# A change to a kernel

A Trainium2 kernel in Tile for eight cores. Each change is traced through the code before it is run; then its result is given, and at the end why.

## The inputs

From the reference program:

~~~python
kernel_name = 'mk_prb_d1_jaxref_r8_76b629'
~~~

The reference program's inputs, by name, type and shape, before any split over the cores:

~~~text
L0_attn_x: bfloat16 [16, 256, 128]
L0_attn_Wq: bfloat16 [128, 128]
L0_attn_bq: bfloat16 [128]
L0_attn_Wk: bfloat16 [128, 128]
L0_attn_bk: bfloat16 [128]
L0_attn_Wv: bfloat16 [128, 128]
L0_attn_bv: bfloat16 [128]
L0_attn_Wo: bfloat16 [128, 128]
L0_attn_bo: bfloat16 [128]
L0_attn_rel_emb: bfloat16 [32, 16]
L0_ffn_router_weight: bfloat16 [8, 128]
L0_ffn_router_bias: bfloat16 [8]
L0_ffn_gate_up_proj: bfloat16 [8, 512, 128]
L0_ffn_gate_up_proj_bias: bfloat16 [8, 512]
L0_ffn_down_proj: bfloat16 [8, 128, 256]
L0_ffn_down_proj_bias: bfloat16 [8, 128]
~~~

## The kernel

This version passes the check below.

~~~python
import math
from contextlib import ExitStack
import ml_dtypes
import numpy as np
import concourse.bass as bass
from concourse import mybir
from concourse.dve_ops import TENSOR_ADD_SAT
from concourse.libnrt import (
    TRN2_NUM_CORES_PER_NODE,
    PhysicalAddress,
    get_dma_mask_from_physical,
    logical_to_physical_core_id,
)
ACT = mybir.ActivationFunctionType
ALU = mybir.AluOpType
AX = mybir.AxisListType
F32 = mybir.dt.float32
BF = mybir.dt.bfloat16
H, HD, D, N, T = 16, 8, 128, 256, 512
E, I = 8, 256
SCALE = HD ** -0.5
ALPHA, LIMIT = 1.702, 7.0
SILU_CAP = ALPHA * LIMIT / (1.0 + math.exp(-ALPHA * LIMIT))
NEG = -1e30
EPS = 1e-5
LIFT = 75.0
NCORES = 8
NODE = TRN2_NUM_CORES_PER_NODE
def input_shard_spec():
    return {"L0_attn_x": (("core_a", "core_b", "hbm"), None, None)}
def _one_hot():
    n = np.arange(N)
    large = 16 + (
        np.log(np.maximum(n, 1).astype(np.float32) / 16) / math.log(128 / 16) * 16
    ).astype(np.int32)
    bucket = np.where(n < 16, n, np.minimum(large, 31))
    table = np.zeros((32, 384), np.float32)
    table[bucket, n + 127] = 1.0
    return table.astype(ml_dtypes.bfloat16)
def _constants():
    c = np.zeros((128, 524), np.float32)
    c[:, 0:128] = np.eye(128)
    c[:, 128:256] = np.eye(128)[:, ::-1]
    for r in range(128):
        h = r // 8
        c[r, 256 + 128 * (h // 8) + 64 + h % 8] = -1.0
    for r in range(64):
        c[r, 512 + r // 8] = 1.0
    for i in range(8):
        c[64 + i, 512 + i] = 1.0
        c[64 + i, 522:524] = 1.0
    return c.astype(ml_dtypes.bfloat16)
def _arms(arm):
    rank = arm.logical % NCORES
    base = arm.logical - rank
    phys = [
        logical_to_physical_core_id(base + r, arm.node_id_4, trn_type="TRN2")
        for r in range(NCORES)
    ]
    masks = [0] + [get_dma_mask_from_physical(phys[r], phys[0]) for r in range(1, NCORES)]
    return rank, phys, masks
def kernel(tc, ins, outs):
    nc = tc.nc
    pe, act, dve, pool = (
        mybir.EngineType.PE, mybir.EngineType.Activation, mybir.EngineType.DVE, mybir.EngineType.Pool,
    )
    x = ins["L0_attn_x"]
    xf = x[:, :, :].flatten_outer_dims()
    out = outs[0]
    gu = ins["L0_ffn_gate_up_proj"][:, :, :].flatten_outer_dims()
    dn = ins["L0_ffn_down_proj"][:, :, :].flatten_outer_dims()
    const_d = nc.inline_tensor(_constants(), name="constants")
    onehot_d = nc.inline_tensor(_one_hot(), name="rel_onehot")
    tz = nc.dram_tensor("rel_rows", [H, 384], BF)
    cd = nc.dram_tensor("combine_rows", [E, T], BF)
    def row(ap):
        return ap[:].rearrange("(o d) -> o d", o=1)
    with (
        tc.sbuf_pool(name="sb", bufs=1) as sb,
        tc.sbuf_pool(name="work", bufs=3) as wk,
        tc.psum_pool(name="psF", bufs=2) as psF,
        tc.psum_pool(name="psO", bufs=1) as psO,
        tc.psum_pool(name="psY", bufs=1) as psY,
        ExitStack() as late,
        tc.manual_schedule(engines={pe, act, dve, pool}),
    ):
        st = sb.tile([64, 128], BF, name="st")
        nc.vector.memset(st[:], 0.0)
        eps = sb.tile([128, 1], F32, name="eps")
        nc.vector.memset(eps[:], EPS)
        xt = sb.tile([128, 4, 128], BF, name="xt")
        nc.sync.dma_start(out=xt[:], in_=xf.rearrange("(p t) d -> p t d", t=4))
        con = sb.tile([128, 524], BF, name="con")
        nc.scalar.dma_start(out=con[:], in_=const_d[:, :])
        rel = sb.tile([32, H], BF, name="rel")
        nc.gpsimd.dma_start(out=rel[:], in_=ins["L0_attn_rel_emb"][:, :])
        oneh = sb.tile([32, 384], BF, name="oneh")
        nc.gpsimd.dma_start(out=oneh[:], in_=onehot_d[:, :])
        wst = sb.tile([128, 4, 128], BF, name="wst")
        nc.sync.dma_start(out=wst[:, 0, :], in_=ins["L0_attn_Wq"][:, :])
        nc.sync.dma_start(out=wst[:, 1, :], in_=ins["L0_attn_Wk"][:, :])
        nc.sync.dma_start(out=st[41:42, :], in_=row(ins["L0_attn_bq"]))
        nc.sync.dma_start(out=st[42:43, :], in_=row(ins["L0_attn_bk"]))
        warm = sb.tile([128, 1], F32, name="warm")
        nc.scalar.activation(warm[:], eps[:], ACT.Sqrt)
        nc.scalar.dma_start(out=wst[:, 2, :], in_=ins["L0_attn_Wv"][:, :])
        nc.gpsimd.dma_start(
            out=st[0:32, :],
            in_=ins["L0_ffn_gate_up_proj_bias"][:, :].rearrange("e (t p) -> (e t) p", p=128),
        )
        nc.gpsimd.dma_start(out=st[32:40, :], in_=ins["L0_ffn_router_weight"][:, :])
        nc.gpsimd.dma_start(out=st[40:41, :], in_=row(ins["L0_attn_bv"]))
        rb = sb.tile([128, E], BF, name="rb")
        nc.gpsimd.dma_start(out=rb[:], in_=row(ins["L0_ffn_router_bias"]).broadcast_to([128, E]))
        nc.scalar.dma_start(out=wst[:, 3, :], in_=ins["L0_attn_Wo"][:, :])
        db = sb.tile([E, 128], BF, name="db")
        nc.sync.dma_start(out=db[:], in_=ins["L0_ffn_down_proj_bias"][:, :])
        bo = sb.tile([1, 128], BF, name="bo")
        nc.sync.dma_start(out=bo[:], in_=row(ins["L0_attn_bo"]))
        guT = sb.tile([128, E * 2 * I], BF, name="guT")
        for i in range(4):
            nc.sync.dma_start_transpose(
                out=guT[:, i * 1024:(i + 1) * 1024], in_=gu[i * 1024:(i + 1) * 1024, :]
            )
        ident, flip = con[:, 0:128], con[:, 128:256]
        ones = sb.tile([1, 128], BF, name="ones")
        nc.vector.memset(ones[:], 1.0)
        zero = sb.tile([128, 1], BF, name="zero")
        nc.vector.memset(zero[:], 0.0)
        wp = sb.tile([128, 2, 2, 128], BF, name="wp")
        nc.vector.memset(wp[:], 0.0)
        va = sb.tile([128, 4, H, HD + 1], BF, name="va")
        nc.vector.memset(va[:, :, :, HD], 1.0)
        tsb = sb.tile([H, 384], BF, name="tsb")
        nc.vector.memset(tsb[:, 0:127], NEG)
        qT = sb.tile([128, 2, T], BF, name="qT")
        nc.vector.memset(qT[64:128], 0.0)
        stats = sb.tile([128, 4, 6], F32, name="stats")
        mv = sb.tile([128, 4, 2], F32, name="mv")
        for t in range(4):
            nc.vector.bn_stats(stats[:, t, :], xt[:, t, :])
        for t in range(4):
            nc.vector.bn_aggr(mv[:, t, :], stats[:, t, :])
        rstd = sb.tile([128, 4], F32, name="rstd")
        nc.scalar.activation(rstd[:], mv[:, :, 1], ACT.Sqrt, bias=eps[:])
        pt = psF.tile([H, 384], F32, name="pt", tag="F")
        nc.tensor.matmul(pt[:], lhsT=rel[:], rhs=oneh[:], start=True, stop=True)
        tmx = sb.tile([H, 2], F32, name="tmx")
        nc.vector.tensor_reduce(tmx[:, 0:1], pt[:, 127:383], axis=AX.X, op=ALU.max)
        nc.vector.tensor_scalar(tmx[:, 1:2], tmx[:, 0:1], -SCALE, None, op0=ALU.mult)
        nc.scalar.activation(tsb[:, 127:384], pt[:, 127:384], ACT.Identity, bias=tmx[:, 1:2], scale=SCALE)
        nc.scalar.activation(warm[:], eps[:], ACT.Exp)
        nc.gpsimd.dma_start(out=tz[:, :], in_=tsb[:])
        bt = sb.tile([128, H, 256], BF, name="bt")
        for h0, h1 in ((0, 2), (2, 8), (8, 16)):
            src = bass.AP(tensor=tz, offset=384 * h0, ap=[[1, 128], [384, h1 - h0], [1, 256]])
            nc.gpsimd.dma_start(out=bt[:, h0:h1, :], in_=src)
        nc.vector.reciprocal(rstd[:], rstd[:])
        xn = sb.tile([128, 4, 128], BF, name="xn")
        for t in range(4):
            nc.vector.tensor_scalar(
                xn[:, t, :], xt[:, t, :], mv[:, t, 0:1], rstd[:, t:t + 1], op0=ALU.subtract, op1=ALU.mult
            )
        wT = sb.tile([128, 4, 128], BF, name="wT")
        early = ExitStack()
        psP = early.enter_context(tc.psum_pool(name="psP", bufs=1))
        pw = psP.tile([128, 4, 128], BF, name="pw")
        pst = psO.tile([128, 2, 64], BF, name="pst", tag="O")
        for w in range(2):
            nc.tensor.transpose(pw[:, w, :], wst[:, w, :], ident)
        nc.vector.tensor_copy(wT[:, 0:2, :], pw[:, 0:2, :])
        nc.vector.tensor_copy(wp[:, :, :, 0:64], pw[:, 0:2, :].rearrange("p w (a c) -> p w a c", a=2))
        xnT = sb.tile([128, T], BF, name="xnT")
        px = psF.tile([128, T], BF, name="px", tag="F")
        for t in range(4):
            nc.tensor.transpose(px[:, t * 128:(t + 1) * 128], xn[:, t, :], ident)
        def tokens(b):
            nc.vector.tensor_copy(
                xnT[:, b * N:(b + 1) * N].rearrange("d (p t) -> d t p", t=4),
                px[:].rearrange("d (t p) -> d t p", t=4)[:, :, 64 * b:64 * b + 64],
            )
        tokens(0)
        nc.tensor.transpose(pst[:, 0, :], st[:], con[0:64, 0:64])
        nc.tensor.transpose(pst[0:64, 1, :], st[:, 64:128], con[0:64, 0:64])
        cols = sb.tile([128, 43], F32, name="cols")
        nc.vector.tensor_copy(cols[:], pst[:, 0, 0:43])
        mask = sb.tile([128, 12], F32, name="mask")
        nc.vector.tensor_copy(mask[:], con[:, 512:524])
        nc.vector.tensor_copy(mask[0:64, 8:12:2], pst[0:64, 0, 41:43])
        nc.vector.tensor_copy(mask[0:64, 9:12:2], pst[0:64, 1, 41:43])
        colb = sb.tile([128, 9], BF, name="colb")
        nc.vector.tensor_copy(colb[:], pst[:, 0, 32:41])
        tokens(1)
        qk = sb.tile([128, 2, T], BF, name="qk")
        kT = sb.tile([128, 2, T], BF, name="kT")
        km = sb.tile([128, 8, 2, T], BF, name="km")
        half = [slice(0, N), slice(N, T)]
        def packed(b):
            pqk = psF.tile([128, 2, N], F32, name="pqk", tag="F")
            for w in (1, 0):
                nc.tensor.matmul(pqk[:, w, :], lhsT=wT[:, w, :], rhs=xnT[:, half[b]], start=True, stop=True)
            for w in (1, 0):
                nc.scalar.activation(qk[:, w, half[b]], pqk[:, w, :], ACT.Identity, bias=cols[:, 41 + w:42 + w])
        def project(w, a, dst):
            nc.tensor.matmul(dst, lhsT=wp[:, w, a, :], rhs=xnT[:], start=True, stop=True)
        def project_out(w, a, src):
            r = 64 + 64 * w
            nc.scalar.activation(
                (qT, kT)[w][0:r, a, :], src[0:r], ACT.Identity, bias=mask[0:r, 8 + 2 * w + a:9 + 2 * w + a]
            )
        packed(0)
        pk0 = psP.tile([128, 512], F32, name="pk0")
        pq0 = psP.tile([128, 512], F32, name="pq0")
        project(1, 0, pk0[:])
        project(0, 0, pq0[:])
        project_out(1, 0, pk0[:])
        project_out(0, 0, pq0[:])
        for w in range(2, 4):
            nc.tensor.transpose(pw[:, w, :], wst[:, w, :], ident)
        pr = psF.tile([128, 4, E], F32, name="pr", tag="F")
        for t in range(4):
            nc.tensor.matmul(pr[:, t, :], lhsT=xnT[:, t * 128:(t + 1) * 128], rhs=colb[:, 0:8], start=True, stop=True)
        lg = sb.tile([128, 4, E], F32, name="lg")
        top = sb.tile([128, 4, 8], F32, name="top")
        sel = sb.tile([128, 4, E], F32, name="sel")
        le = sb.tile([128, 4, E], F32, name="le")
        ee = sb.tile([128, 4, E], F32, name="ee")
        es = sb.tile([128, 4], F32, name="es")
        cmb = sb.tile([128, 4, E], BF, name="cmb")
        kx = sb.tile([128, 2, T], BF, name="kx")
        pk = sb.tile([128, 2, T], BF, name="pk")
        top1 = sb.tile([128, T], BF, name="top1")
        def scan(j, b):
            op, init = ((ALU.max, NEG), (ALU.min, -NEG))[j]
            nc.vector.tensor_tensor_scan(
                kx[:, j, half[b]], zero[:].broadcast_to([128, N]), qk[:, 1, half[b]], init, op0=ALU.add, op1=op
            )
        def ends(b):
            c = half[b]
            nc.vector.tensor_tensor(pk[:, :, c], kx[:, :, c], qk[:, 0:1, c].broadcast_to([128, 2, N]), op=ALU.mult)
        def larger(b):
            c = half[b]
            nc.vector.tensor_tensor(top1[:, c], pk[:, 0, c], pk[:, 1, c], op=ALU.max)
        shifts = {}
        def shift_in(b, tiles):
            psh = psF.tile([128, 2, N], F32, name="psh", tag="F")
            for a in tiles:
                nc.tensor.matmul(
                    psh[:, a, :], lhsT=con[:, 256 + 128 * a:384 + 128 * a], rhs=top1[:, half[b]], start=True, stop=True
                )
            shifts[b] = psh
        def shift_out(b, tiles):
            psh = shifts[b]
            c = slice(tiles[0], tiles[-1] + 1)
            nc.scalar.activation(qT[64:72, c, half[b]], psh[64:72, c], ACT.Copy, bias=LIFT)
        def one_head(eng, i, a, b):
            c = half[b]
            if eng is nc.vector:
                eng.tensor_scalar(km[:, i, a, c], kT[:, a, c], mask[:, i:i + 1], None, op0=ALU.mult)
            else:
                eng.tensor_tensor(km[:, i, a, c], kT[:, a, c], mask[:, i:i + 1].broadcast_to([128, N]), op=ALU.mult)
        scan(0, 0)
        nc.vector.tensor_copy(wT[:, 2:4, :], pw[:, 2:4, :])
        pk1 = psP.tile([128, 512], F32, name="pk1")
        pq1 = psY.tile([128, 512], F32, name="pq1", tag="Y")
        project(1, 1, pk1[:])
        project(0, 1, pq1[:])
        project_out(1, 1, pk1[:])
        project_out(0, 1, pq1[:])
        pv = psO.tile([128, 4, 128], F32, name="pv", tag="O")
        for t in range(4):
            nc.tensor.matmul(pv[:, t, :], lhsT=xnT[:, t * 128:(t + 1) * 128], rhs=wT[:, 2, :], start=True, stop=True)
        early.close()
        psS = late.enter_context(tc.psum_pool(name="psS", bufs=2, reuse_waits="tile"))
        ss = []
        for i in range(8):
            one_head(nc.gpsimd, i, 1, 0)
        scan(1, 0)
        one_head(nc.vector, 0, 0, 0)
        ends(0)
        one_head(nc.vector, 1, 0, 0)
        larger(0)
        nc.vector.tensor_tensor(lg[:], pr[:], rb[:].unsqueeze(1).broadcast_to([128, 4, E]), op=ALU.add)
        one_head(nc.vector, 2, 0, 0)
        for t in range(4):
            nc.vector.max(top[:, t, :], lg[:, t, :])
        def biases(step):
            s = psS.tile([128, 2, 512], F32, name="s", tag="S")
            for j in range(2):
                h = 2 * (step % 8) + j
                nc.tensor.matmul(s[:, j, 0:256], lhsT=flip, rhs=bt[:, h, :], start=True, stop=False)
                nc.tensor.matmul(s[:, j, 256:384], lhsT=flip, rhs=bt[:, h, 0:128], start=False, stop=False)
            ss.append(s)
        def products(step):
            s, q0 = ss[step], step // 8 * N
            for j in range(2):
                h = 2 * (step % 8) + j
                a, i = h // 8, h % 8
                nc.tensor.matmul(
                    s[:, j, 0:256], lhsT=km[:, i, a, q0:q0 + 128], rhs=qT[:, a, q0:q0 + N], start=False, stop=False
                )
                nc.tensor.matmul(
                    s[:, j, 256:384], lhsT=km[:, i, a, q0 + 128:q0 + N], rhs=qT[:, a, q0 + 128:q0 + N],
                    start=False, stop=True,
                )
        biases(0)
        shift_in(0, (0,))
        shift_out(0, (0,))
        nc.vector.tensor_tensor(le[:], lg[:], top[:, :, 0:1].broadcast_to([128, 4, E]), op=ALU.subtract)
        nc.vector.tensor_tensor(sel[:], lg[:], top[:, :, 3:4].broadcast_to([128, 4, E]), op=ALU.is_ge)
        products(0)
        nc.scalar.activation(ee[:], le[:], ACT.Exp)
        one_head(nc.vector, 3, 0, 0)
        nc.vector.tensor_copy(va[:, :, :, 0:HD], pv[:].rearrange("p t (h e) -> p t h e", h=H))
        nc.vector.tensor_tensor(ee[:], ee[:], sel[:], op=ALU.mult)
        one_head(nc.vector, 4, 0, 0)
        nc.vector.reduce_sum(es[:], ee[:], axis=AX.X)
        one_head(nc.vector, 5, 0, 0)
        nc.vector.reciprocal(es[:], es[:])
        one_head(nc.vector, 6, 0, 0)
        nc.vector.tensor_tensor(cmb[:], ee[:], es[:].unsqueeze(2).broadcast_to([128, 4, E]), op=ALU.mult)
        one_head(nc.vector, 7, 0, 0)
        biases(1)
        products(1)
        pc = psF.tile([E, T], BF, name="pc", tag="F")
        for t in range(4):
            nc.tensor.transpose(pc[:, t * 128:(t + 1) * 128], cmb[:, t, :], ident)
        cS = sb.tile([E, T], BF, name="cS")
        nc.vector.tensor_scalar(cS[:], pc[:], 1.0 / ALPHA, None, op0=ALU.mult)
        nc.sync.dma_start(out=cd[:, :], in_=cS[:])
        cb = sb.tile([128, E, T], BF, name="cb")
        for j in range(2):
            nc.sync.dma_start(
                out=cb[:, 4 * j:4 * j + 4, :],
                in_=bass.AP(tensor=cd, offset=4 * j * T, ap=[[0, 128], [T, 4], [1, T]]),
            )
        dnT = sb.tile([128, 2, E * 128], BF, name="dnT")
        nc.sync.dma_start_transpose(out=dnT[:], in_=dn)
        cT = sb.tile([E, T], BF, name="cT")
        nc.vector.tensor_copy(cT[:], pc[:])
        for i in range(8):
            one_head(nc.gpsimd, i, 1, 1)
        u1 = sb.tile([128, 16, T], BF, name="u1")
        sg = sb.tile([128, 16, T], BF, name="sg")
        gb = sb.tile([128, 32], F32, name="gb")
        ub = sb.tile([128, 32], F32, name="ub")
        nc.vector.tensor_scalar(ub[:], cols[:, 0:32], 1.0, None, op0=ALU.add)
        nc.vector.tensor_scalar(gb[:], cols[:, 0:32], ALPHA, None, op0=ALU.mult)
        ups = [(e, i) for e in range(E) for i in range(2)]
        def up(step):
            e, i = ups[step]
            pu = psF.tile([128, T], F32, name="pu", tag="F")
            col = e * 2 * I + I + i * 128
            nc.tensor.matmul(pu[:], lhsT=guT[:, col:col + 128], rhs=xnT[:], start=True, stop=True)
            jc = e * 4 + 2 + i
            nc.vector.custom_op(
                TENSOR_ADD_SAT, out=u1[:, step, :], in0=pu[:],
                in1=ub[:, jc:jc + 1].broadcast_to([128, T]), s0=LIMIT + 1.0, s1=1.0 - LIMIT,
            )
            nc.gpsimd.tensor_tensor(u1[:, step, :], u1[:, step, :], cb[:, ups[step][0], :], op=ALU.mult)
        def gates(pair):
            pg = psS.tile([128, 2, 512], F32, name="pg", tag="S")
            for k in range(2):
                e, i = ups[2 * pair + k]
                col = e * 2 * I + i * 128
                nc.tensor.matmul(pg[:, k, :], lhsT=guT[:, col:col + 128], rhs=xnT[:], start=True, stop=True)
            for k in range(2):
                e, i = ups[2 * pair + k]
                jc = e * 4 + i
                nc.scalar.activation(
                    sg[:, 2 * pair + k, :], pg[:, k, :], ACT.Silu, bias=gb[:, jc:jc + 1], scale=ALPHA
                )
        oT = sb.tile([128, T], BF, name="oT")
        ll = sb.tile([128, 2, 2, H], F32, name="ll")
        y = None
        for step in range(16):
            b, hp = step // 8, step % 8
            p = wk.tile([128, 2, 384], BF, name="p", tag="P")
            nc.scalar.activation(p[:], ss[step][:, :, 0:384], ACT.Exp)
            if step == 0:
                shift_in(0, (1,))
                shift_out(0, (1,))
            if step == 1:
                packed(1)
            if step == 4:
                shift_out(1, (0, 1))
            if hp == 0:
                o = psO.tile([128, 2, H, HD + 1], F32, name="o", tag="O")
            if step == 3:
                shift_in(1, (0, 1))
            if step >= 2:
                up(step - 2)
            for j in range(2):
                h = 2 * hp + j
                v0, v1 = va[:, 2 * b, h, :], va[:, 2 * b + 1, h, :]
                nc.tensor.matmul(o[:, 0, h, :], lhsT=p[:, j, 0:128], rhs=v0, start=True, stop=True)
                nc.tensor.matmul(o[:, 1, h, :], lhsT=p[:, j, 128:256], rhs=v0, start=True, stop=False)
                nc.tensor.matmul(o[:, 1, h, :], lhsT=p[:, j, 256:384], rhs=v1, start=False, stop=True)
            if step + 2 < 16:
                biases(step + 2)
                products(step + 2)
            if step == 1:
                scan(0, 1)
                scan(1, 1)
                ends(1)
                larger(1)
                pb = psF.tile([1, 128], F32, name="pb", tag="F")
                nc.tensor.matmul(pb[:], lhsT=colb[:, 8:9], rhs=wT[:, 3, :], start=True, stop=True)
                brow = sb.tile([1, 128], BF, name="brow")
                nc.vector.tensor_tensor(brow[:], pb[:], bo[:], op=ALU.add)
            if step == 2:
                y = psY.tile([128, 4, 128], F32, name="y", tag="Y")
                nc.tensor.matmul(
                    y[:].rearrange("p t d -> p (t d)"), lhsT=ident, rhs=xt[:].rearrange("p t d -> p (t d)"),
                    start=True, stop=False,
                )
                for t in range(4):
                    nc.tensor.matmul(y[:, t, :], lhsT=cT[:, t:T:4], rhs=db[:], start=False, stop=False)
                for t in range(4):
                    nc.tensor.matmul(y[:, t, :], lhsT=ones[:], rhs=brow[:], start=False, stop=False)
            if 2 <= step < 6:
                for i in range(2 * step - 4, 2 * step - 2):
                    one_head(nc.vector, i, 0, 1)
            if hp == 7:
                nc.vector.tensor_scalar(ll[:, b], o[:, :, :, HD], 1e-30, None, op0=ALU.max)
                rl = wk.tile([128, 2, H], F32, name="rl", tag="rl")
                nc.vector.reciprocal(rl[:], ll[:, b])
                on = wk.tile([128, 2, H, HD], BF, name="on", tag="on")
                nc.vector.tensor_tensor(
                    on[:], o[:, :, :, 0:HD], rl[:].unsqueeze(3).broadcast_to([128, 2, H, HD]), op=ALU.mult
                )
                if b == 1:
                    up(14)
                    up(15)
                    gates(0)
                    gates(1)
                po = psF.tile([128, N], BF, name="po", tag="F")
                for t in range(2):
                    nc.tensor.transpose(po[:, t * 128:(t + 1) * 128], on[:, t, :, :].rearrange("p h e -> p (h e)"), ident)
                nc.vector.tensor_copy(oT[:, half[b]], po[:])
        def cap(step):
            nc.vector.tensor_scalar(sg[:, step, :], sg[:, step, :], SILU_CAP, None, op0=ALU.min)
        def down(step):
            e, i = ups[step]
            ac = wk.tile([128, T], BF, name="ac", tag="ac")
            nc.vector.tensor_tensor(ac[:], sg[:, step, :], u1[:, step, :], op=ALU.mult)
            for t in range(4):
                nc.tensor.matmul(
                    y[:, t, :], lhsT=ac[:, t:T:4], rhs=dnT[:, i, e * 128:(e + 1) * 128],
                    start=False, stop=(step == 15 and t == 3),
                )
        cap(0)
        for t in range(4):
            nc.tensor.matmul(y[:, t, :], lhsT=oT[:, t:T:4], rhs=wT[:, 3, :], start=False, stop=False)
        for step in range(16):
            if step % 2 == 0 and step // 2 + 2 < 8:
                gates(step // 2 + 2)
            if step < 15:
                cap(step + 1)
            down(step)
        every = sb.tile([128, NCORES, 4, 128], BF, name="every")
        mine = sb.tile([128, 4, 128], BF, name="mine")
        nc.gpsimd.memset(every[:], 0.0)
        nc.vector.tensor_copy(mine[:, 0:2], y[:, 0:2])
        nc.scalar.copy(mine[:, 2:4], y[:, 2:4])
        with tc.collective(replica_groups=[list(range(NCORES))], shared_outs=[every[:]], sems=1) as cc:
            (recv,) = cc.sems
            for arm in tc.SwitchCoreId([mybir.EngineType.Pool], n=4 * NODE):
                rank, phys, masks = _arms(arm)
                if rank:
                    to = PhysicalAddress.from_phys(phys[0])
                    cc.remote_dma(
                        every[:, rank], mine[:], remote_sem=recv, pid=to.pnc, routing_id=to.rid,
                        dma_engine_mask=masks[rank],
                    )
                else:
                    cc.wait_entry_barrier(synchronizes=[every[:]])
                    cc.wait_inc(recv, sum(bin(k).count("1") for k in masks), acquire=[every[:]])
        of = out[:, :, :].flatten_outer_dims().rearrange("(r p t) d -> p r t d", p=128, t=4)
        nc.scalar.dma_start(out=of[:, 0], in_=mine[:])
        nc.sync.dma_start(out=of[:, 1:NCORES], in_=every[:, 1:NCORES])
~~~

## The check

Each version is built for the chip and then run in the instruction-level simulator with its race detector on. The run must end, and the outputs must be finite and agree with the reference within bounds. A version can fail by a data race, a semaphore race, a deadlock, NaN or inf, wrong values, a read of memory that it has not written, or a refusal by the build. The simulator fills memory that was never written with NaN and refuses most reads of bytes that still belong to an earlier tile. Tile gives a tile its slot at its first write; tiles of one tag take their slots in the order in which the code first writes them, while other ready work may be reordered; a deadlock over slots is found when the kernel is built. The race detector takes semaphore waits and drains, with what follows from them, as order. Queue order serves between TensorE's matmuls and transposes, except in the row-tile case below; on another engine it does not order a compute instruction's write after an earlier compute instruction's read, whatever the distance. It also counts as data races, when nothing orders them, two engines on one PSUM bank and 32-partition quadrant, reads included; two matmuls from different row tiles of one tiling mode into one bank and quadrant; and two Pool instructions in which different Q7 cores both read or both write the same 16 partitions, the cores being counted from each operand's start partition. A wait on an engine's compute instruction covers its earlier compute instructions. Most reads of SBUF or PSUM bytes last written under another tensor's name are refused, padding included.

## Change 1, to the kernel above

~~~diff
--- before.py
+++ after.py
@@ -38,7 +38,7 @@
     table[bucket, n + 127] = 1.0
     return table.astype(ml_dtypes.bfloat16)
 def _constants():
-    c = np.zeros((128, 524), np.float32)
+    c = np.zeros((128, 780), np.float32)
     c[:, 0:128] = np.eye(128)
     c[:, 128:256] = np.eye(128)[:, ::-1]
     for r in range(128):
@@ -49,6 +49,8 @@
     for i in range(8):
         c[64 + i, 512 + i] = 1.0
         c[64 + i, 522:524] = 1.0
+    for h in range(16):
+        c[h, 524 + 128 * (h // 8) + 64 + h % 8] = 1.0
     return c.astype(ml_dtypes.bfloat16)
 def _arms(arm):
     rank = arm.logical % NCORES
@@ -90,12 +92,12 @@
         nc.vector.memset(eps[:], EPS)
         xt = sb.tile([128, 4, 128], BF, name="xt")
         nc.sync.dma_start(out=xt[:], in_=xf.rearrange("(p t) d -> p t d", t=4))
-        con = sb.tile([128, 524], BF, name="con")
+        rel = sb.tile([32, H], BF, name="rel")
+        nc.scalar.dma_start(out=rel[:], in_=ins["L0_attn_rel_emb"][:, :])
+        oneh = sb.tile([32, 384], BF, name="oneh")
+        nc.scalar.dma_start(out=oneh[:], in_=onehot_d[:, :])
+        con = sb.tile([128, 780], BF, name="con")
         nc.scalar.dma_start(out=con[:], in_=const_d[:, :])
-        rel = sb.tile([32, H], BF, name="rel")
-        nc.gpsimd.dma_start(out=rel[:], in_=ins["L0_attn_rel_emb"][:, :])
-        oneh = sb.tile([32, 384], BF, name="oneh")
-        nc.gpsimd.dma_start(out=oneh[:], in_=onehot_d[:, :])
         wst = sb.tile([128, 4, 128], BF, name="wst")
         nc.sync.dma_start(out=wst[:, 0, :], in_=ins["L0_attn_Wq"][:, :])
         nc.sync.dma_start(out=wst[:, 1, :], in_=ins["L0_attn_Wk"][:, :])
@@ -135,6 +137,10 @@
         nc.vector.memset(tsb[:, 0:127], NEG)
         qT = sb.tile([128, 2, T], BF, name="qT")
         nc.vector.memset(qT[64:128], 0.0)
+        pt = psF.tile([H, 384], F32, name="pt", tag="F")
+        nc.tensor.matmul(pt[:], lhsT=rel[:], rhs=oneh[:], start=True, stop=True)
+        nc.scalar.activation(tsb[:, 127:384], pt[:, 127:384], ACT.Copy, scale=SCALE)
+        nc.gpsimd.dma_start(out=tz[:, :], in_=tsb[:])
         stats = sb.tile([128, 4, 6], F32, name="stats")
         mv = sb.tile([128, 4, 2], F32, name="mv")
         for t in range(4):
@@ -143,19 +149,16 @@
             nc.vector.bn_aggr(mv[:, t, :], stats[:, t, :])
         rstd = sb.tile([128, 4], F32, name="rstd")
         nc.scalar.activation(rstd[:], mv[:, :, 1], ACT.Sqrt, bias=eps[:])
-        pt = psF.tile([H, 384], F32, name="pt", tag="F")
-        nc.tensor.matmul(pt[:], lhsT=rel[:], rhs=oneh[:], start=True, stop=True)
-        tmx = sb.tile([H, 2], F32, name="tmx")
-        nc.vector.tensor_reduce(tmx[:, 0:1], pt[:, 127:383], axis=AX.X, op=ALU.max)
-        nc.vector.tensor_scalar(tmx[:, 1:2], tmx[:, 0:1], -SCALE, None, op0=ALU.mult)
-        nc.scalar.activation(tsb[:, 127:384], pt[:, 127:384], ACT.Identity, bias=tmx[:, 1:2], scale=SCALE)
         nc.scalar.activation(warm[:], eps[:], ACT.Exp)
-        nc.gpsimd.dma_start(out=tz[:, :], in_=tsb[:])
+        tmx = sb.tile([H, 1], F32, name="tmx")
+        nc.vector.tensor_reduce(tmx[:], pt[:, 127:383], axis=AX.X, op=ALU.max)
         bt = sb.tile([128, H, 256], BF, name="bt")
         for h0, h1 in ((0, 2), (2, 8), (8, 16)):
             src = bass.AP(tensor=tz, offset=384 * h0, ap=[[1, 128], [384, h1 - h0], [1, 256]])
             nc.gpsimd.dma_start(out=bt[:, h0:h1, :], in_=src)
         nc.vector.reciprocal(rstd[:], rstd[:])
+        tmb = sb.tile([H, 1], BF, name="tmb")
+        nc.vector.tensor_scalar(tmb[:], tmx[:], -SCALE, None, op0=ALU.mult)
         xn = sb.tile([128, 4, 128], BF, name="xn")
         for t in range(4):
             nc.vector.tensor_scalar(
@@ -217,7 +220,11 @@
         project_out(0, 0, pq0[:])
         for w in range(2, 4):
             nc.tensor.transpose(pw[:, w, :], wst[:, w, :], ident)
-        pr = psF.tile([128, 4, E], F32, name="pr", tag="F")
+        pr = psF.tile([128, 5, E], F32, name="pr", tag="F")
+        for a in range(2):
+            nc.tensor.matmul(
+                pr[:, 4, a:a + 1], lhsT=con[0:H, 524 + 128 * a:652 + 128 * a], rhs=tmb[:], start=True, stop=True
+            )
         for t in range(4):
             nc.tensor.matmul(pr[:, t, :], lhsT=xnT[:, t * 128:(t + 1) * 128], rhs=colb[:, 0:8], start=True, stop=True)
         lg = sb.tile([128, 4, E], F32, name="lg")
@@ -251,8 +258,10 @@
             shifts[b] = psh
         def shift_out(b, tiles):
             psh = shifts[b]
-            c = slice(tiles[0], tiles[-1] + 1)
-            nc.scalar.activation(qT[64:72, c, half[b]], psh[64:72, c], ACT.Copy, bias=LIFT)
+            for a in tiles:
+                nc.scalar.activation(
+                    qT[64:72, a, half[b]], psh[64:72, a], ACT.Identity, bias=lb[64:72, a:a + 1]
+                )
         def one_head(eng, i, a, b):
             c = half[b]
             if eng is nc.vector:
@@ -260,7 +269,6 @@
             else:
                 eng.tensor_tensor(km[:, i, a, c], kT[:, a, c], mask[:, i:i + 1].broadcast_to([128, N]), op=ALU.mult)
         scan(0, 0)
-        nc.vector.tensor_copy(wT[:, 2:4, :], pw[:, 2:4, :])
         pk1 = psP.tile([128, 512], F32, name="pk1")
         pq1 = psY.tile([128, 512], F32, name="pq1", tag="Y")
         project(1, 1, pk1[:])
@@ -276,11 +284,14 @@
         for i in range(8):
             one_head(nc.gpsimd, i, 1, 0)
         scan(1, 0)
+        nc.vector.tensor_copy(wT[:, 2:4, :], pw[:, 2:4, :])
+        ends(0)
+        lb = sb.tile([128, 2], F32, name="lb")
+        nc.vector.tensor_scalar(lb[:], pr[:, 4, 0:2], LIFT, None, op0=ALU.add)
         one_head(nc.vector, 0, 0, 0)
-        ends(0)
         one_head(nc.vector, 1, 0, 0)
         larger(0)
-        nc.vector.tensor_tensor(lg[:], pr[:], rb[:].unsqueeze(1).broadcast_to([128, 4, E]), op=ALU.add)
+        nc.vector.tensor_tensor(lg[:], pr[:, 0:4, :], rb[:].unsqueeze(1).broadcast_to([128, 4, E]), op=ALU.add)
         one_head(nc.vector, 2, 0, 0)
         for t in range(4):
             nc.vector.max(top[:, t, :], lg[:, t, :])
@@ -459,23 +470,25 @@
                 cap(step + 1)
             down(step)
         every = sb.tile([128, NCORES, 4, 128], BF, name="every")
-        mine = sb.tile([128, 4, 128], BF, name="mine")
+        mine = [sb.tile([128, 2, 128], BF, name=f"mine{k}") for k in range(2)]
         nc.gpsimd.memset(every[:], 0.0)
-        nc.vector.tensor_copy(mine[:, 0:2], y[:, 0:2])
-        nc.scalar.copy(mine[:, 2:4], y[:, 2:4])
+        nc.vector.tensor_copy(mine[0][:], y[:, 0:2])
+        nc.scalar.copy(mine[1][:], y[:, 2:4])
         with tc.collective(replica_groups=[list(range(NCORES))], shared_outs=[every[:]], sems=1) as cc:
             (recv,) = cc.sems
             for arm in tc.SwitchCoreId([mybir.EngineType.Pool], n=4 * NODE):
                 rank, phys, masks = _arms(arm)
                 if rank:
                     to = PhysicalAddress.from_phys(phys[0])
-                    cc.remote_dma(
-                        every[:, rank], mine[:], remote_sem=recv, pid=to.pnc, routing_id=to.rid,
-                        dma_engine_mask=masks[rank],
-                    )
+                    for k in range(2):
+                        cc.remote_dma(
+                            every[:, rank, 2 * k:2 * k + 2], mine[k][:], remote_sem=recv, pid=to.pnc,
+                            routing_id=to.rid, dma_engine_mask=masks[rank],
+                        )
                 else:
                     cc.wait_entry_barrier(synchronizes=[every[:]])
-                    cc.wait_inc(recv, sum(bin(k).count("1") for k in masks), acquire=[every[:]])
+                    cc.wait_inc(recv, 2 * sum(bin(k).count("1") for k in masks), acquire=[every[:]])
         of = out[:, :, :].flatten_outer_dims().rearrange("(r p t) d -> p r t d", p=128, t=4)
-        nc.scalar.dma_start(out=of[:, 0], in_=mine[:])
+        for k in range(2):
+            nc.scalar.dma_start(out=of[:, 0, 2 * k:2 * k + 2], in_=mine[k][:])
         nc.sync.dma_start(out=of[:, 1:NCORES], in_=every[:, 1:NCORES])
~~~

### Trace

1. Hunks in diff order.
 - `_constants`: 524 → 780 columns; rows 0-15 get a one-hot at column `524 + 128*(h//8) + 64 + h%8`.
 - Loads: `rel`, `oneh` move from the Pool queue to the Activation queue; `con` becomes [128, 780] bf16.
 - `pt`, its matmul, the `tsb` activation (now Copy, scale only) and the `tz` store move ahead of `stats`; the old block goes.
 - `tmx` shrinks to [16, 1]; `tmb` bf16 [16, 1] is new.
 - `pr` grows to [128, 5, 8] (tag F) with two one-column matmuls into row 4.
 - `shift_out`: one Identity activation per `a`, bias `lb[64:72, a:a+1]`.
 - The copy `wT[:, 2:4, :]` from `pw[:, 2:4, :]` leaves its place after `scan(0, 0)` and comes back after `scan(1, 0)`; `ends(0)` moves up; `lb` [128, 2] F32 is new; `lg` reads `pr[:, 0:4, :]`.
 - `mine` becomes two tiles; two remote DMAs per rank; the `recv` count doubles; two output stores.

2. Constants and loads. Column 524 + 128 + 127 = 779 is the last index, within 780. `con` grows by 512 bytes per partition. Earlier column reads (`ident`, `flip`, 256-511, 512:524) are unchanged. `rel` and `oneh` are plain bf16 loads by their tile types, and the Activation queue issues plain DMAs. The `pt` matmul reads both after their DMAs in the code, so Tile supplies the waits.

3. The early `pt` block. `tsb[:, 0:127]` is memset before it, and `tsb[:, 127:384]` is written by the activation from PSUM columns 127:384 before `tz` is stored. Does ScalarE share the `pt` bank with VectorE unordered? The reduce on `pt[:, 127:383]` comes later in the code on another engine, and Tile serializes same-bank pairs of two engines within a tensor, so this closes. The `bt` loads still follow the `tz` store.

4. Tag F slots, 2. First writes go: `pt`, `px`, `pqk`(0), `pr`, `psh`(0), `pc`. `pqk` needs `pt` released, which takes the activation and the reduce; both stand before `xn` and wait on nothing later. `pr` needs `px` released, that is `tokens(0)` and `tokens(1)`, both earlier on VectorE. `psh`(0) needs `pqk`(0) released, by the two `qk` activations. No cycle appears in this chain.

5. `pr` row 4. `lhsT=con[0:16, 524+128a:652+128a]` with `rhs=tmb` [16, 1] gives M = 128, N = 1. For a = 0, output partition 64+i receives `tmb[i]`; for a = 1, `tmb[8+i]`; the other rows are 0. Each matmul starts a group, and none accumulates afterwards. The PSUM page of the Trainium skill says a first matmul clears bits, not data, so the four later router matmuls leave row 4 standing. Both kinds start at row 0. 5 × 8 × 4 = 160 bytes fit one bank.

6. Does the arithmetic still hold? Previously the bias table carried `-SCALE*max` per head; now it is added through `lb = LIFT - SCALE*max` into `qT[64+i, a]`, multiplied by `km` row 64+i, which is 1 for head i by `mask` columns 0-7 and `kT` rows biased by columns 10 and 11. That term is constant along the keys of one query, so its bf16 rounding cancels in the softmax ratio. Values agree here.

7. `lb` order. It is assigned before the first call `shift_out(0, (0,))`, so the closure finds it. VectorE reads `pr` and `rb` after their writers. `lb[64:72, a:a+1]` is a legal per-partition bias starting at partition 64, like `psh[64:72, a]`.

8. The moved copy. The code after the change runs as follows:
 `scan(0, 0)`; `pk1`, `pq1`, their `project` and `project_out`; then
 `nc.tensor.matmul(pv[:, t, :], lhsT=xnT[...], rhs=wT[:, 2, :], start=True, stop=True)` for t = 0..3; `early.close()`; `psS`; eight Pool `one_head` calls; `scan(1, 0)`; and only then `nc.vector.tensor_copy(wT[:, 2:4, :], pw[:, 2:4, :])`.
 Does another line write `wT[:, 2, :]` before the `pv` matmuls? The writers of `wT` are `wT[:, 0:2, :]` from `pw[:, 0:2, :]` and this copy. `wp` is a different tile. There is no third writer.

9. Could lines hidden between the two hunks move `pv`? One hunk ends near old 265 and the next starts at old 276; both sides differ by the same offset of 8 there, so `pv` and `early.close()` stay where they were.

10. Could Tile still order the copy first? Tile tracks dependencies from the order in which instructions are traced. A read traced before the write becomes a write-after-read: the copy waits for the matmuls. So on every schedule t = 0 streams `wT[:, 2, :]`, 128 partitions × 128 bf16, never written. `wT` comes from `sb` with one slot of its own name, so no earlier pass filled those bytes. They hold the simulator's NaN fill. `va` takes `pv`, and from there NaN would reach `o`, `on`, `oT` and `y`.

11. The same copy also reads `pw` after `early.close()` has closed `psP`. `psS` has written nothing yet at that point (`biases(0)` comes later), so the bytes are probably intact. Whether the builder refuses use of a tile after its pool closes is not shown in the printed lines.

12. `wT[:, 3, :]` is read in the loop at step 1 (`pb`) and at the end, both after the copy; only slice 2 is hit.

13. Collective tail. Two DMAs per sending rank, each over `masks[rank]`; the wait is doubled to match. `mine[0]` and `mine[1]` are each fully written (VectorE `y[:, 0:2]`, ScalarE `y[:, 2:4]`), a pair on the same bank of one tensor that Tile serializes. `every[:, rank, 0:2]` and `2:4` are disjoint and cover the row.

14. Weighing. The certain fault is the `pv` matmul reading `wT[:, 2, :]` before its only writer, on every schedule. NaN in the outputs would be its consequence, met later. A builder refusal over `pw` after the close is possible but is not shown by the code. The forecast is a failure at the read of unwritten `wT`.

Verdict before the run: it reads memory that it has not written, or goes out of bounds (chance of passing: 3 in 100).

### Result

The version read memory that it had not written, or went out of bounds.

~~~text
concourse.bass_interp.WorkerFailure: Worker process crashed during simulation: 1 (exit code 1), 2 (exit code 1), 3 (exit code 1), 4 (exit code 1), 5 (exit code 1), 6 (exit code 1), 7 (exit code 1), 8 (exit code 1)
Worker 1 raised RuntimeError: Attempt to read data for sbuf tensor wT_189 (id: 31) accessed memory that's uninitialized
(The other workers' errors are in this exception's `raised`, and on stderr.)
~~~

## Trying a fix

Steps 8 and 10 found it: the message's `wT_189` is the tile `wT`, whose slice `wT[:, 2, :]` the `pv` matmuls read before its only writer. The repair must put that copy before `pv`; its old place also precedes `early.close()`, which settles step 11.

~~~diff
--- before.py
+++ after.py
@@ -270,4 +270,5 @@
                 eng.tensor_tensor(km[:, i, a, c], kT[:, a, c], mask[:, i:i + 1].broadcast_to([128, N]), op=ALU.mult)
         scan(0, 0)
+        nc.vector.tensor_copy(wT[:, 2:4, :], pw[:, 2:4, :])
         pk1 = psP.tile([128, 512], F32, name="pk1")
         pq1 = psY.tile([128, 512], F32, name="pq1", tag="Y")
@@ -285,5 +286,4 @@
             one_head(nc.gpsimd, i, 1, 0)
         scan(1, 0)
-        nc.vector.tensor_copy(wT[:, 2:4, :], pw[:, 2:4, :])
         ends(0)
         lb = sb.tile([128, 2], F32, name="lb")
~~~

The copy now follows the transposes into `pw` and precedes every reader of `wT[:, 2:4, :]`, so no NaN fill is read. `ends(0)` and `lb` keep their new places. No tile or slot is added. What remains is what the early stop may have hidden: row 4 of `pr`, the new bias in `shift_out`, and the doubled `recv` count. The row's data survives later clears, and two sends per rank match the count, so a pass is likely. Chance of passing: 87 in 100.

The patched version passed the check.

The run confirms that the copy ahead of `pv` ends the unwritten read and that nothing hidden behind it fails the check; the patched version was not run on a chip. The patch cures the fault. It gives up one part of the change, the copy's place after `scan(1, 0)`; anywhere between the transposes into `pw` and the `pv` matmuls would do. No run tested each of the other hunks alone.

## Why change 1 failed

The rule comes from the description of Tile, which tracks dependencies through the access history in the order in which the code issues accesses: a read issued before the write makes the write wait, and does not itself wait. Before the change the copy stood just after `scan(0, 0)`, so each `pv` matmul had a true read-after-write dependency on it.

A chip would be harmed too (not run): it would multiply whatever bytes SBUF held, so V, and with it the attention output, would be wrong.

The trace in hindsight. The forecast was right. Steps 8 and 10 decided it, and they hold. Step 9 placed `pv` by hunk offsets, since its lines were not in the diff; the printed kernel supports it. Step 11 left open whether the build refuses `pw` after `early.close()`; the first run reached simulation, so the build did not refuse it. The patched version no longer has that late read. The worry that the early stop hid a second fault, in row 4 of `pr`, in `shift_out` or in the doubled count, did not come true in the check.

To carry over. When a write that fills part of a tile is moved later in the code, list every reader of that slice between the old and new places: Tile turns a reader left in front into one that the write waits for, not the reverse.
